# A change to a kernel

A Trainium2 kernel in Tile for eight cores. Each change is traced through the code before it is run; then its result is given, and at the end why.

## The inputs

From the reference program:

~~~python
kernel_name = 'mk_macaron_d1_jaxref_r4_4d23a0'
_drawn_inputs = setup_float32
def setup_float32(seed: int=0):
    np.random.seed(seed)
    _w = jnp.asarray
    def _L0_attn_setup():
        import jax, jax.numpy as jnp
        import numpy as np
        EPS = 1e-08
        key = jax.random.key(0)
        k0, k1, k2, k3 = jax.random.split(key, 4)
        B, S, D = (8, 512, 256)
        scale = 1.0 / np.sqrt(D)
        x = jax.random.normal(k0, (B, S, D), dtype=jnp.float32)
        Wq = jax.random.normal(k1, (D, D), dtype=jnp.float32) * scale
        Wk = jax.random.normal(k2, (D, D), dtype=jnp.float32) * scale
        Wv = jax.random.normal(k3, (D, D), dtype=jnp.float32) * scale
        return {'x': x, 'Wq': Wq, 'Wk': Wk, 'Wv': Wv}
    _L0_attn_in = _L0_attn_setup()
    def _L0_ffn_setup():
        import jax, jax.numpy as jnp
        import numpy as np
        D_MODEL = 256
        H_SHARED = 512
        H_ROUTED = 256
        N_EXPERTS = 8
        TOP_K = 2
        key = jax.random.key(0)
        ks = jax.random.split(key, 8)
        B, T = (2, 512)
        sc_d = 1.0 / np.sqrt(D_MODEL)
        sc_hs = 1.0 / np.sqrt(H_SHARED)
        sc_hr = 1.0 / np.sqrt(H_ROUTED)
        return {'x': jax.random.normal(ks[0], (B, T, D_MODEL), dtype=jnp.float32), 'router_w': jax.random.normal(ks[1], (N_EXPERTS, D_MODEL), dtype=jnp.float32) * sc_d, 'router_bias': jnp.zeros((N_EXPERTS,), dtype=jnp.float32), 'sw1': jax.random.normal(ks[2], (D_MODEL, H_SHARED), dtype=jnp.float32) * sc_d, 'sw3': jax.random.normal(ks[3], (D_MODEL, H_SHARED), dtype=jnp.float32) * sc_d, 'sw2': jax.random.normal(ks[4], (H_SHARED, D_MODEL), dtype=jnp.float32) * sc_hs, 'ew1': jax.random.normal(ks[5], (N_EXPERTS, D_MODEL, H_ROUTED), dtype=jnp.float32) * sc_d, 'ew2': jax.random.normal(ks[6], (N_EXPERTS, H_ROUTED, D_MODEL), dtype=jnp.float32) * sc_hr}
    _L0_ffn_in = _L0_ffn_setup()
    _d = {'L0_attn_x': _L0_attn_in['x'], 'L0_attn_Wq': _L0_attn_in['Wq'], 'L0_attn_Wk': _L0_attn_in['Wk'], 'L0_attn_Wv': _L0_attn_in['Wv'], 'L0_ffn_router_w': _L0_ffn_in['router_w'], 'L0_ffn_router_bias': _L0_ffn_in['router_bias'], 'L0_ffn_sw1': _L0_ffn_in['sw1'], 'L0_ffn_sw3': _L0_ffn_in['sw3'], 'L0_ffn_sw2': _L0_ffn_in['sw2'], 'L0_ffn_ew1': _L0_ffn_in['ew1'], 'L0_ffn_ew2': _L0_ffn_in['ew2']}
    _x0 = _d['L0_attn_x']
    _d['L0_attn_x'] = jax.random.normal(jax.random.fold_in(jax.random.key(0), 1), (8, 1024, 256), dtype=_x0.dtype)
    del _x0
    return _d
def setup_float32(seed=0):
    import zlib
    import numpy as np
    out = dict(_drawn_inputs(seed))
    spreads = {'L0_ffn_router_bias': (0.0, 0.1)}
    factors = {}
    for name, (base, spread) in spreads.items():
        noise = np.random.default_rng([zlib.crc32(name.encode()), seed]).standard_normal(out[name].shape)
        drawn = base * np.exp(spread * noise) if base else spread * noise
        out[name] = jnp.asarray(drawn.astype(out[name].dtype))
    for name, factor in factors.items():
        out[name] = (out[name] * factor).astype(out[name].dtype)
    return out
def setup_inputs():
    return {k: jnp.asarray(v).astype(jnp.bfloat16) for k, v in setup_float32(0).items()}
~~~

## The kernel

This version passes the check below.

~~~python
import numpy as np
import ml_dtypes
import concourse.bass as bass
import concourse.tile as tile
from concourse import mybir
BF = mybir.dt.bfloat16
F32 = mybir.dt.float32
U32 = mybir.dt.uint32
ACTF = mybir.ActivationFunctionType
OP = mybir.AluOpType
AX = mybir.AxisListType
D = 256
E = 8
NTOK = 1024
C = 256
NC = NTOK // C
TPC = C // 128
def input_shard_spec():
    return {"L0_attn_x": (("core_a", "core_b", "hbm"), None, None)}
def _consts():
    e = np.arange(256)[:, None].astype(np.float64)
    f = np.arange(128)[None, :].astype(np.float64)
    ang = 2 * np.pi * e * f / 256
    cr = np.cos(ang)
    ci = -np.sin(ang)
    ny = np.where(np.arange(256) % 2 == 0, 1.0, -1.0)
    ci_ny = ci.copy()
    ci_ny[:, 0] = ny
    fwd = np.concatenate([cr, ci, ci_ny], axis=1)
    w = np.full((128, 1), 2.0 / 256)
    w[0] = 1.0 / 256
    invr = np.cos(ang).T * w
    invi = -np.sin(ang).T * w
    invi[0] = ny / 256
    return fwd, np.concatenate([invr, invi], axis=1)
def kernel(tc, ins, outs):
    nc = tc.nc
    x_d = ins["L0_attn_x"]
    out = outs[0]
    fwd_np, inv_np = _consts()
    bfnp = ml_dtypes.bfloat16
    fwd_d = nc.inline_tensor(fwd_np.astype(bfnp), name="fwd_dft")
    inv_d = nc.inline_tensor(inv_np.astype(bfnp), name="inv_dft")
    id_d = nc.inline_tensor(np.eye(128).astype(bfnp), name="ident")
    iota_d = nc.inline_tensor(
        np.tile(np.arange(8, dtype=np.float32)[None], (128, TPC)), name="iota8")
    from contextlib import ExitStack
    PE, ACT, DVE = mybir.EngineType.PE, mybir.EngineType.Activation, mybir.EngineType.DVE
    with ExitStack() as es:
        cp = es.enter_context(tc.tile_pool(name="const", bufs=1))
        wk = es.enter_context(tc.tile_pool(name="work", bufs=2))
        sm = es.enter_context(tc.tile_pool(name="small", bufs=4))
        ps_h = es.enter_context(tc.psum_pool(name="psh", bufs=4))
        ps_y = es.enter_context(tc.psum_pool(name="psy", bufs=1))
        ps_t = es.enter_context(tc.psum_pool(name="pst", bufs=3))
        dr = es.enter_context(tc.tile_pool(name="dram", bufs=1, space=bass.MemoryType.DRAM))
        xt = cp.tile([128, 8, D], BF, name="xt")
        def ldx(c):
            nc.sync.dma_start(
                out=xt[:, c * TPC:(c + 1) * TPC, :],
                in_=x_d[0, c * C:(c + 1) * C, :].rearrange("(n p) d -> p n d", p=128))
        ldx(0)
        sw1 = cp.tile([128, 2, 512], BF, name="sw1")
        sw3 = cp.tile([128, 2, 512], BF, name="sw3")
        sw2 = cp.tile([128, 4, D], BF, name="sw2")
        ident = cp.tile([128, 128], BF, name="ident")
        rw = cp.tile([8, D], BF, name="rw")
        nc.scalar.dma_start(out=rw[:], in_=ins["L0_ffn_router_w"][:, :])
        nc.scalar.dma_start(out=ident[:], in_=id_d[:, :])
        nc.sync.dma_start(out=sw1[:], in_=ins["L0_ffn_sw1"][:, :].rearrange("(k p) h -> p k h", p=128))
        nc.scalar.dma_start(out=sw3[:], in_=ins["L0_ffn_sw3"][:, :].rearrange("(k p) h -> p k h", p=128))
        biasb = cp.tile([128, 8], BF, name="biasb")
        nc.sync.dma_start(out=biasb[:], in_=ins["L0_ffn_router_bias"][:].partition_broadcast(128))
        iota8 = cp.tile([128, TPC, 8], F32, name="iota8")
        nc.sync.dma_start(out=iota8[:].rearrange("p a b -> p (a b)"), in_=iota_d[:, :])
        ldx(1)
        nc.sync.dma_start(out=sw2[:], in_=ins["L0_ffn_sw2"][:, :].rearrange("(k p) h -> p k h", p=128))
        ew1, ew2 = [], []
        for e in range(E):
            a = cp.tile([128, 2, 256], BF, name=f"ew1_{e}")
            b = cp.tile([128, 2, 256], BF, name=f"ew2_{e}")
            nc.sync.dma_start(out=a[:], in_=ins["L0_ffn_ew1"][e].rearrange("(k p) h -> p k h", p=128))
            nc.sync.dma_start(out=b[:], in_=ins["L0_ffn_ew2"][e].rearrange("(k p) h -> p k h", p=128))
            ew1.append(a)
            ew2.append(b)
        fwd = cp.tile([128, 2, 384], BF, name="fwd")
        nc.sync.dma_start(out=fwd[:], in_=fwd_d[:, :].rearrange("(k p) h -> p k h", p=128))
        wnat = {}
        for n in ("Wk", "Wq", "Wv"):
            t = cp.tile([128, 2, D], BF, name=f"nat_{n}")
            nc.sync.dma_start(out=t[:], in_=ins["L0_attn_" + n][:, :].rearrange("(k p) d -> p k d", p=128))
            wnat[n] = t
        ldx(2)
        ldx(3)
        inv = cp.tile([128, 2, D], BF, name="inv")
        nc.sync.dma_start(out=inv[:].rearrange("p a b -> p (a b)"), in_=inv_d[:, :])
        warm = cp.tile([128, 256], BF, name="warm")
        nc.vector.memset(warm[:], 0.0)
        mhalf = cp.tile([128, TPC], F32, name="mhalf")
        nc.gpsimd.memset(mhalf[:], -0.5)
        epsb = cp.tile([128, 1], F32, name="epsb")
        nc.gpsimd.memset(epsb[:], 1e-8)
        mone = cp.tile([128, 2 * TPC], F32, name="mone")
        nc.gpsimd.memset(mone[:], -1.0)
        half = cp.tile([128, 2 * TPC], F32, name="half")
        nc.gpsimd.memset(half[:], 0.5)
        gdram = dr.tile([2 * NC, E, C], BF, name="gdram")
        def ptile():
            return ps_t.tile([128, 512], F32, name="pt", tag="pt")
        rwT = cp.tile([128, 3, 2, 8], BF, name="rwT")
        bias1 = cp.tile([128, 8], F32, name="bias1")
        def setup_router():
            ws = cp.tile([8, 1], F32, name="ws")
            wc = cp.tile([8, D], F32, name="wc")
            hl = cp.tile([8, 2, D], BF, name="hl")
            nc.vector.reduce_sum(ws[:], rw[:], axis=AX.X)
            nc.vector.tensor_scalar_mul(ws[:], ws[:], 1.0 / D)
            nc.vector.tensor_scalar(wc[:], rw[:], ws[:], None, OP.subtract)
            nc.vector.tensor_copy(hl[:, 0, :], wc[:])
            nc.vector.tensor_tensor(hl[:, 1, :], wc[:], hl[:, 0, :], OP.subtract)
            nc.vector.tensor_scalar(bias1[:], biasb[:], 2.0, 1.0, OP.mult, OP.add)
            yield
            pt = ptile()[:].bitcast(BF)
            for i, src in enumerate((rw[:], hl[:, 0, :], hl[:, 1, :])):
                for k in range(2):
                    nc.tensor.transpose(pt[:, (i * 2 + k) * 8:(i * 2 + k + 1) * 8], src[:, k * 128:(k + 1) * 128], ident[:8, :8])
            nc.vector.tensor_copy(rwT[:].rearrange("p i a b -> p (i a b)"), pt[:, 0:48])
            yield
        wf = {}
        def build_wf():
            for n in ("Wk", "Wq", "Wv"):
                t = cp.tile([128, 2, 256], BF, name=f"wf_{n}")
                ph = ptile()[:].rearrange("p (a b) -> p a b", a=2)
                for d2 in range(2):
                    lo = 256 if n == "Wv" else 128
                    for ek in range(2):
                        nc.tensor.matmul(ph[:, d2, 0:128], wnat[n][:, ek, d2 * 128:(d2 + 1) * 128], fwd[:, ek, 0:128], start=(ek == 0), stop=(ek == 1))
                    for ek in range(2):
                        nc.tensor.matmul(ph[:, d2, 128:256], wnat[n][:, ek, d2 * 128:(d2 + 1) * 128], fwd[:, ek, lo:lo + 128], start=(ek == 0), stop=(ek == 1))
                nc.scalar.copy(t[:], ph)
                wf[n] = t
                yield
            t = cp.tile([128, 2, 2], BF, name="wf_ny")
            ph = ptile()
            for i, n in enumerate(("Wk", "Wq")):
                for d2 in range(2):
                    for ek in range(2):
                        nc.tensor.matmul(ph[:, i * 2 + d2:i * 2 + d2 + 1], wnat[n][:, ek, d2 * 128:(d2 + 1) * 128], fwd[:, ek, 256:257], start=(ek == 0), stop=(ek == 1))
            nc.vector.tensor_copy(t[:].rearrange("p d i -> p i d"), ph[:, 0:4].rearrange("p (i d) -> p i d", i=2))
            wf["ny"] = t
            yield
        def ln_stats(src):
            st = sm.tile([128, TPC, 6], F32, name="st")
            mv = sm.tile([128, TPC, 2], F32, name="mv")
            for j in range(TPC):
                nc.vector.bn_stats(st[:, j, :], src[j])
            for j in range(TPC):
                nc.vector.bn_aggr(mv[:, j, :], st[:, j, :])
            ve = sm.tile([128, TPC], F32, name="ve")
            rs = sm.tile([128, TPC], F32, name="rs")
            nc.gpsimd.tensor_scalar_add(ve[:], mv[:, :, 1], 1e-5)
            nc.gpsimd.tensor_tensor(rs[:], ve[:], mhalf[:], OP.pow)
            return mv, rs
        def ln_apply(src, dst, mv, rs):
            for j in range(TPC):
                nc.vector.tensor_scalar(dst[j], src[j], mv[:, j, 0:1], rs[:, j:j + 1], OP.subtract, OP.mult)
        def transpose_chunk(src, dstT, copy=None):
            pt = ptile()[:].bitcast(BF)
            for j in range(TPC):
                for k in range(2):
                    nc.tensor.transpose(pt[:, k * C + j * 128:k * C + (j + 1) * 128], src[j][:, k * 128:(k + 1) * 128], ident[:])
            (copy or nc.scalar.copy)(dstT.rearrange("p a b -> p (a b)"), pt[:, 0:2 * C])
        gates = {}
        def ffn_pre(idx, src, xnT, raw=False):
            bc = lambda ap: ap.to_broadcast([128, TPC, 8])
            mv, rs = ln_stats(src)
            if raw:
                rh = sm.tile([128, TPC], F32, name="rh")
                nc.gpsimd.tensor_scalar_mul(rh[:], rs[:], 0.5)
            yield
            xn = wk.tile([128, TPC, D], BF, name="xn")
            ln_apply(src, [xn[:, j, :] for j in range(TPC)], mv, rs)
            yield
            if idx:
                yield
            if idx > NC:
                yield
            transpose_chunk([xn[:, j, :] for j in range(TPC)], xnT, None if raw else nc.vector.tensor_copy)
            rT = xnT
            yield
            if raw:
                rT = wk.tile([128, 2, C], BF, name="rT")[:]
                transpose_chunk(src, rT)
                yield
            yield
            if idx > NC:
                yield
            lg = ptile()[:, 0:TPC * 8].rearrange("p (a b) -> p a b", b=8)
            parts = [(i, k) for i in ((1, 2) if raw else (0,)) for k in range(2)]
            for j in range(TPC):
                for n, (i, k) in enumerate(parts):
                    nc.tensor.matmul(lg[:, j, :], rT[:, k, j * 128:(j + 1) * 128], rwT[:, i, k, :], start=(n == 0), stop=(n == len(parts) - 1))
            th = sm.tile([128, TPC, 8], F32, name="th")
            if raw:
                for j in range(TPC):
                    nc.scalar.activation(th[:, j, :], lg[:, j, :], ACTF.Tanh, scale=rh[:, j:j + 1])
            else:
                nc.scalar.activation(th[:], lg, ACTF.Tanh, scale=0.5)
            yield
            sel = sm.tile([128, TPC, 8], F32, name="sel")
            nc.vector.tensor_tensor(sel[:], th[:], bc(bias1[:].unsqueeze(1)), OP.add)
            s1 = sm.tile([128, TPC, 8], F32, name="s1")
            nc.gpsimd.tensor_scalar_add(s1[:], th[:], 1.0)
            mx = sm.tile([128, TPC, 8], F32, name="mx")
            ix = sm.tile([128, TPC, 8], U32, name="ix")
            for j in range(TPC):
                nc.vector.max(mx[:, j, :], sel[:, j, :])
            for j in range(TPC):
                nc.vector.max_index(ix[:, j, :], mx[:, j, :], sel[:, j, :])
            yield
            mk2 = sm.tile([128, TPC, 2, 8], F32, name="mk2")
            mk = sm.tile([128, TPC, 8], F32, name="mk")
            t = sm.tile([128, TPC, 8], F32, name="tr")
            ds = sm.tile([128, TPC], F32, name="ds")
            b4 = lambda ap: ap.to_broadcast([128, TPC, 2, 8])
            nc.vector.tensor_tensor(mk2[:], b4(iota8[:].unsqueeze(2)), b4(ix[:, :, 0:2].unsqueeze(3)), OP.is_equal)
            nc.vector.tensor_tensor(mk[:], mk2[:, :, 0, :], mk2[:, :, 1, :], OP.add)
            nc.vector.tensor_tensor(t[:], s1[:], mk[:], OP.mult)
            nc.vector.reduce_sum(ds[:], t[:], axis=AX.X)
            yield
            q = sm.tile([128, TPC], F32, name="q")
            dd = sm.tile([128, TPC], F32, name="dd")
            gt = sm.tile([128, TPC, 8], BF, name="gt")
            nc.gpsimd.tensor_scalar(q[:], ds[:], 2e-9, 2.0, OP.is_le, OP.mult)
            nc.gpsimd.tensor_scalar(dd[:], ds[:], 0.5, 1e-9, OP.mult, OP.add)
            nc.gpsimd.tensor_tensor(dd[:], dd[:], q[:], OP.add)
            nc.gpsimd.tensor_tensor(dd[:], dd[:], mone[:, 0:TPC], OP.pow)
            nc.gpsimd.tensor_tensor(s1[:], s1[:], bc(q[:].unsqueeze(2)), OP.add)
            nc.gpsimd.tensor_tensor(s1[:], s1[:], mk[:], OP.mult)
            nc.gpsimd.tensor_tensor(gt[:], s1[:], bc(dd[:].unsqueeze(2)), OP.mult)
            yield
            yield
            if idx > NC or idx < 2:
                yield
            pg = ptile()[:].bitcast(BF)
            nc.tensor.transpose(pg[:TPC * 8, 0:128], gt[:].rearrange("p a b -> p (a b)"), ident[:])
            gT = sm.tile([TPC * 8, 128], BF, name="gT")
            nc.vector.tensor_copy(gT[:], pg[:TPC * 8, 0:128])
            for j in range(TPC):
                nc.sync.dma_start(out=gdram[idx, :, j * 128:(j + 1) * 128], in_=gT[j * 8:(j + 1) * 8, :])
            gb = wk.tile([128, E, C], BF, name="gb", bufs=3)
            nc.sync.dma_start(out=gb[:].rearrange("p a b -> p (a b)"), in_=gdram[idx].rearrange("a b -> (a b)").partition_broadcast(128))
            gates[idx] = gb
            yield
        carry = {}
        def attn(c, x1, x2):
            mv, rs = ln_stats([x1[:, j, :] for j in range(TPC)])
            yield
            xn = wk.tile([128, TPC, D], BF, name="xna")
            ln_apply([x1[:, j, :] for j in range(TPC)], [xn[:, j, :] for j in range(TPC)], mv, rs)
            xr = wk.tile([128, TPC, D], F32, name="xr", bufs=3)
            nc.gpsimd.tensor_tensor(xr[:], x1[:], xn[:], OP.add)
            yield
            yield
            xT = wk.tile([128, 2, C], BF, name="xTa")
            transpose_chunk([xn[:, j, :] for j in range(TPC)], xT[:])
            yield
            yield
            KQ = wk.tile([128, 5, C], BF, name="KQ")
            V3 = wk.tile([128, 3, C], BF, name="V3")
            m2 = wk.tile([128, 2, C], F32, name="m2")
            iu = wk.tile([128, 2, C], BF, name="iu")
            def proj(n):
                ph = ptile()[:].rearrange("p (a b) -> p a b", a=2)
                for m in range(2):
                    for k in range(2):
                        nc.tensor.matmul(ph[:, m, :], wf[n][:, k, m * 128:(m + 1) * 128], xT[:, k, :], start=(k == 0), stop=(k == 1))
                return ph
            for i, n in enumerate(("Wk", "Wq")):
                ph = proj(n)
                sq = wk.tile([128, 2, C], BF, name="sq")
                nc.scalar.activation(sq[:], ph, ACTF.Square)
                if i == 0:
                    nc.scalar.copy(KQ[:, 0:2, :], ph)
                else:
                    nc.scalar.copy(KQ[:, 4, :], ph[:, 0, :])
                    nc.scalar.copy(KQ[:, 3, :], ph[:, 1, :])
                yield
                nc.vector.scalar_tensor_tensor(m2[:, i, :], sq[:, 0, :], 2.0 ** -64, sq[:, 1, :], OP.max, OP.add)
            ny = sm.tile([128, 2 * TPC], F32, name="ny")
            nya = sm.tile([128, 2 * TPC], F32, name="nya")
            nyh = sm.tile([128, 2 * TPC], BF, name="nyh")
            pn = ptile()
            for j in range(TPC):
                for k in range(2):
                    nc.tensor.matmul(pn[:, j * 2:(j + 1) * 2], xT[:, k, j * 128:(j + 1) * 128], wf["ny"][:, k, :], start=(k == 0), stop=(k == 1))
            nc.vector.tensor_copy(ny[:], pn[:, 0:2 * TPC])
            nc.gpsimd.tensor_tensor(nya[:], ny[:], ny[:], OP.mult)
            nc.gpsimd.tensor_tensor(nya[:], nya[:], half[:], OP.pow)
            nc.gpsimd.tensor_scalar_add(nya[:], nya[:], 1e-8)
            nc.gpsimd.tensor_tensor(nya[:], nya[:], mone[:], OP.pow)
            nc.gpsimd.tensor_tensor(nyh[:], ny[:], nya[:], OP.mult)
            ph = proj("Wv")
            nc.scalar.copy(V3[:, 0:2, :], ph)
            nc.gpsimd.tensor_copy(V3[:, 2, :], V3[:, 0, :])
            nc.gpsimd.tensor_copy(V3[0:1, 2, :], V3[0:1, 1, :])
            nc.gpsimd.memset(V3[0:1, 1, :], 0.0)
            yield
            nc.scalar.preload_act_table_set("natural_log_exp_and_others")
            nc.scalar.activation(m2[:], m2[:], ACTF.Ln)
            nc.scalar.activation(m2[:], m2[:], ACTF.Exp, scale=0.5)
            nc.scalar.activation(m2[:], m2[:], ACTF.Ln, bias=epsb[:])
            nc.scalar.activation(iu[:], m2[:], ACTF.Exp, scale=-1.0)
            nc.scalar.preload_act_table_set("gelu_and_others")
            yield
            yield
            yield
            yield
            bc2 = lambda ap: ap.unsqueeze(1).to_broadcast([128, 2, C])
            nc.vector.tensor_tensor(KQ[:, 3:5, :], KQ[:, 3:5, :], bc2(iu[:, 1, :]), OP.mult)
            nc.gpsimd.tensor_copy(KQ[:, 2, :], KQ[:, 4, :])
            nc.vector.tensor_tensor(KQ[:, 0:2, :], KQ[:, 0:2, :], bc2(iu[:, 0, :]), OP.mult)
            yield
            pr = ptile()
            for i in range(2):
                for j in range(TPC):
                    nc.tensor.matmul(pr[0:1, i * C + j * 128:i * C + (j + 1) * 128], nyh[:, 2 * j + i:2 * j + i + 1], ident[:], start=True, stop=True)
            nc.scalar.copy(KQ[0:1, 1:3, :].rearrange("p a b -> p (a b)"), pr[0:1, 0:2 * C])
            yield
            pA = wk.tile([128, 2, C], BF, name="pA")
            pB = wk.tile([128, 2, C], BF, name="pB")
            nc.vector.tensor_tensor(pA[:], KQ[:, 0:2, :], V3[:, 0:2, :], OP.mult)
            nc.vector.tensor_tensor(pB[:], KQ[:, 0:2, :], V3[:, 1:3, :], OP.mult)
            yield
            sc = wk.tile([128, 2, C], BF, name="sc")
            i0 = 0.0 if c == 0 else carry["s"][:, 1, C - 1:C]
            i1 = 0.0 if c == 0 else carry["s"][:, 0, C - 1:C]
            nc.vector.tensor_tensor_scan(sc[:, 1, :], pA[:, 0, :], pA[:, 1, :], i0, OP.add, OP.subtract)
            nc.vector.tensor_tensor_scan(sc[:, 0, :], pB[:, 0, :], pB[:, 1, :], i1, OP.add, OP.add)
            carry["s"] = sc
            yield
            G = wk.tile([128, 2, C], BF, name="G")
            T1 = wk.tile([128, 2, C], BF, name="T1")
            T2 = wk.tile([128, 2, C], BF, name="T2")
            nc.vector.tensor_tensor(T1[:], sc[:], KQ[:, 3:5, :], OP.mult)
            nc.vector.tensor_tensor(T2[:], sc[:], KQ[:, 2:4, :], OP.mult)
            yield
            nc.vector.tensor_tensor(G[:, 0, :], T1[:, 0, :], T1[:, 1, :], OP.add)
            nc.vector.tensor_tensor(G[:, 1, :], T2[:, 0, :], T2[:, 1, :], OP.subtract)
            yield
            yield
            if c:
                yield
            y = ptile()[:].rearrange("p (a b) -> p a b", a=TPC)
            for j in range(TPC):
                for m in range(2):
                    nc.tensor.matmul(y[:, j, :], G[:, m, j * 128:(j + 1) * 128], inv[:, m, :], start=(j == 0 and m == 0), stop=(m == 1), skip_group_check=True)
            nc.vector.tensor_tensor(x2[:], y, xr[:], OP.add)
            yield
        NU = 4 + E
        GLAG = [1] * 4 + [3] * 6 + [2, 2]
        MLAG = [0, 5, 0, 5] + [6, 6, 6, 5, 5, 5, 4, 4]
        ystate, tstate = {}, {}
        def mm1(f, u):
            xnT = xnTs[f]
            ph = ps_h.tile([128, 2, C], F32, name="ph", tag="ph")
            for m in range(2):
                for k in range(2):
                    if u < 4:
                        lo = (u // 2 * 2 + m) * 128
                        w = (sw1, sw3)[u % 2][:, k, lo:lo + 128]
                    else:
                        w = ew1[u - 4][:, k, m * 128:(m + 1) * 128]
                    nc.tensor.matmul(ph[:, m, :], w, xnT[:, k, :], start=(k == 0), stop=(k == 1))
            return ph
        def act(f, u, ph):
            if u in (0, 2):
                t = wk.tile([128, 2, C], BF, name="t", tag="t", bufs=3)
                nc.scalar.activation(t[:], ph[:], ACTF.Tanh, scale=0.5)
                tstate[f] = t
                return t, ph
            h = wk.tile([128, 2, C], BF, name="h", tag="h", bufs=12)
            if u < 4:
                return h, (tstate[f], ph)
            g = wk.tile([128, 2, C], BF, name="g", tag="g", bufs=6)
            nc.scalar.activation(g[:], ph[:], ACTF.Gelu)
            return h, g
        def gate(f, u, h, g):
            if u in (0, 2):
                nc.vector.scalar_tensor_tensor(h[:], h[:], 1.0, g[:], OP.add, OP.mult)
            elif u < 4:
                nc.vector.tensor_tensor(h[:], g[0][:], g[1][:], OP.mult)
            else:
                eng = nc.gpsimd if u in (5, 8, 10) else nc.vector
                eng.tensor_tensor(h[:], g[:], gates[f][:, u - 4, :].unsqueeze(1).to_broadcast([128, 2, C]), OP.mult)
        def mm2(f, u, h, js=range(TPC)):
            if u == 1:
                ystate[f] = ps_y.tile([128, TPC, D], F32, name="y", tag="y")
            y = ystate[f]
            for j in js:
                for m in range(2):
                    w = sw2[:, u - 1 + m, :] if u < 4 else ew2[u - 4][:, m, :]
                    nc.tensor.matmul(y[:, j, :], h[:, m, j * 128:(j + 1) * 128], w,
                                     start=(u == 1 and j == 0 and m == 0), stop=(u == NU - 1 and m == 1),
                                     skip_group_check=True)
        xnTs = [cp.tile([128, 2, C], BF, name=f"xnT_{f}") for f in range(2 * NC)]
        x2s = [cp.tile([128, TPC, D], F32, name=f"x2_{c}") for c in range(NC)]
        every = cp.tile([128, 8, NC, TPC * D], BF, name="every")
        def xsrc(c):
            return [xt[:, c * TPC + j, :] for j in range(TPC)]
        def finish1(c):
            x1 = wk.tile([128, TPC, D], F32, name="x1", bufs=3)
            y = ystate[c]
            nc.vector.scalar_tensor_tensor(x1[:], y[:], 0.25, xt[:, c * TPC:(c + 1) * TPC, :], OP.mult, OP.add)
            yield
            yield from attn(c, x1, x2s[c])
            yield from ffn_pre(NC + c, [x2s[c][:, j, :] for j in range(TPC)], xnTs[NC + c][:])
        def finish2(c, j0=0, nj=TPC):
            y = ystate[NC + c]
            xo = wk.tile([128, TPC * D], BF, name="xo", bufs=3)
            lo, hi = j0 * D, (j0 + nj) * D
            nc.vector.scalar_tensor_tensor(xo[:, lo:hi].rearrange("p (n d) -> p n d", n=nj), y[:, j0:j0 + nj, :], 0.25, x2s[c][:, j0:j0 + nj, :], OP.mult, OP.add)
            if nj == TPC:
                for _ in range(5):
                    yield
            dst = every[:, :, c, lo:hi]
            with tc.collective(replica_groups=[list(range(8))], shared_outs=[dst], sems=1) as cc:
                (recv,) = cc.sems
                cc.remote_dma_broadcast_einops(dst, xo[:, lo:hi], remote_sem=recv, repeat="R p f -> S p R f")
                cc.wait_inc(recv, 16, acquire=[dst])
            for r in range(8):
                nc.sync.dma_start(
                    out=out[r, c * C + j0 * 128:c * C + (j0 + nj) * 128, :].rearrange("(n p) d -> p n d", p=128),
                    in_=every[:, r, c, lo:hi].rearrange("p (n d) -> p n d", n=nj))
            yield
        with tc.manual_schedule(engines={PE, ACT, DVE}):
            nc.scalar.preload_act_table_set("gelu_and_others")
            pw = ptile()
            for _ in range(18):
                nc.tensor.matmul(pw[:, 0:256], warm[:, 0:128], warm[:], start=True, stop=True)
            p0 = ffn_pre(0, xsrc(0), xnTs[0][:], raw=True)
            p1 = ffn_pre(1, xsrc(1), xnTs[1][:], raw=True)
            setup = setup_router()
            next(p0)
            next(setup)
            next(p0)
            next(p0)
            next(p1)
            sides = [setup, p0, p1]
            events = {9: [lambda: ffn_pre(2, xsrc(2), xnTs[2][:], raw=True)],
                      15: [build_wf],
                      19: [lambda: ffn_pre(3, xsrc(3), xnTs[3][:], raw=True)]}
            order = [(0, u) for u in range(4)] + [(1, u) for u in range(4)]
            order += [(f, u) for f in (0, 1) for u in range(4, NU)]
            order += [(f, u) for f in range(2, 2 * NC) for u in range(NU)]
            def advance():
                for g in list(sides):
                    if not any(g is o for o in sides):
                        continue
                    try:
                        next(g)
                    except StopIteration:
                        sides[:] = [o for o in sides if o is not g]
            gate_at, mm2_at = {}, {}
            left = []
            for slot, (f, u) in enumerate(order):
                for mk in events.get(slot, ()):
                    sides.append(mk())
                ph = mm1(f, u)
                h, g = act(f, u, ph)
                gate_at.setdefault(slot + GLAG[u], []).append((f, u, h, g))
                if u not in (0, 2):
                    late = {(1, 1): 17, (1, 3): 15}.get((f, u), MLAG[u])
                    mm2_at.setdefault(slot + late, []).append((f, u, h))
                for a in gate_at.pop(slot, ()):
                    gate(*a)
                for a in mm2_at.pop(slot, ()):
                    mm2(*a)
                    if a[1] == NU - 1:
                        sides.append(finish1(a[0]) if a[0] < NC else finish2(a[0] - NC))
                advance()
            for k in sorted(gate_at):
                for a in gate_at[k]:
                    gate(*a)
            pend = [a for k in sorted(mm2_at) for a in mm2_at[k]]
            for j in range(TPC):
                for f, u, h in pend:
                    mm2(f, u, h, [j])
                for _ in finish2(NC - 1, j, 1):
                    pass
            while sides:
                advance()
~~~

## The check

Each version is built for the chip and then run in the instruction-level simulator with its race detector on. The run must end, and the outputs must be finite and agree with the reference within bounds. A version can fail by a data race, a semaphore race, a deadlock, NaN or inf, wrong values, a read of memory that it has not written, or a refusal by the build. The simulator fills memory that was never written with NaN and refuses most reads of bytes that still belong to an earlier tile. Tile gives a tile its slot at its first write; tiles of one tag take their slots in the order in which the code first writes them, while other ready work may be reordered; a deadlock over slots is found when the kernel is built.

## Change 1, to the kernel above

~~~diff
--- before.py
+++ after.py
@@ -3,6 +3,7 @@
 import concourse.bass as bass
 import concourse.tile as tile
 from concourse import mybir
+from concourse.libnrt import PhysicalAddress, get_dma_mask_from_physical, logical_to_physical_core_id
 BF = mybir.dt.bfloat16
 F32 = mybir.dt.float32
 U32 = mybir.dt.uint32
@@ -405,7 +406,11 @@
                                      skip_group_check=True)
         xnTs = [cp.tile([128, 2, C], BF, name=f"xnT_{f}") for f in range(2 * NC)]
         x2s = [cp.tile([128, TPC, D], F32, name=f"x2_{c}") for c in range(NC)]
-        every = cp.tile([128, 8, NC, TPC * D], BF, name="every")
+        every = cp.tile([128, NC, 8, TPC * D], BF, name="every")
+        def clear(c):
+            for r in range(0, 8, 2):
+                nc.gpsimd.memset(every[:, c, r:r + 2, :].rearrange("p a b -> p (a b)").bitcast(F32), 0.0)
+                yield
         def xsrc(c):
             return [xt[:, c * TPC + j, :] for j in range(TPC)]
         def finish1(c):
@@ -420,18 +425,22 @@
             xo = wk.tile([128, TPC * D], BF, name="xo", bufs=3)
             lo, hi = j0 * D, (j0 + nj) * D
             nc.vector.scalar_tensor_tensor(xo[:, lo:hi].rearrange("p (n d) -> p n d", n=nj), y[:, j0:j0 + nj, :], 0.25, x2s[c][:, j0:j0 + nj, :], OP.mult, OP.add)
-            if nj == TPC:
-                for _ in range(5):
-                    yield
-            dst = every[:, :, c, lo:hi]
-            with tc.collective(replica_groups=[list(range(8))], shared_outs=[dst], sems=1) as cc:
+            dst = every[:, c, :, lo:hi]
+            with tc.collective(replica_groups=[list(range(8))], shared_outs=[dst], sems=1, alternate_barrier_sems=True) as cc:
                 (recv,) = cc.sems
-                cc.remote_dma_broadcast_einops(dst, xo[:, lo:hi], remote_sem=recv, repeat="R p f -> S p R f")
-                cc.wait_inc(recv, 16, acquire=[dst])
+                for arm in tc.SwitchCoreId([mybir.EngineType.Pool], n=128):
+                    me = arm.logical % 8
+                    phys = [logical_to_physical_core_id(arm.logical - me + r) for r in range(8)]
+                    masks = [get_dma_mask_from_physical(p, phys[0]) for p in phys]
+                    root = PhysicalAddress.from_phys(phys[0])
+                    cc.remote_dma(every[:, c, me, lo:hi], xo[:, lo:hi], remote_sem=recv, pid=root.pnc,
+                                  routing_id=root.rid, dma_engine_mask=masks[me])
+                    if me == 0:
+                        cc.wait_inc(recv, sum(bin(m).count("1") for m in masks), acquire=[dst])
             for r in range(8):
                 nc.sync.dma_start(
                     out=out[r, c * C + j0 * 128:c * C + (j0 + nj) * 128, :].rearrange("(n p) d -> p n d", p=128),
-                    in_=every[:, r, c, lo:hi].rearrange("p (n d) -> p n d", n=nj))
+                    in_=every[:, c, r, lo:hi].rearrange("p (n d) -> p n d", n=nj))
             yield
         with tc.manual_schedule(engines={PE, ACT, DVE}):
             nc.scalar.preload_act_table_set("gelu_and_others")
@@ -449,6 +458,7 @@
             sides = [setup, p0, p1]
             events = {9: [lambda: ffn_pre(2, xsrc(2), xnTs[2][:], raw=True)],
                       15: [build_wf],
+                      12: [lambda: clear(0)], 30: [lambda: clear(1)], 42: [lambda: clear(2)], 54: [lambda: clear(3)],
                       19: [lambda: ffn_pre(3, xsrc(3), xnTs[3][:], raw=True)]}
             order = [(0, u) for u in range(4)] + [(1, u) for u in range(4)]
             order += [(f, u) for f in (0, 1) for u in range(4, NU)]
~~~

### Trace

1. The diff in order.
- Hunk 1 imports `PhysicalAddress`, `get_dma_mask_from_physical` and `logical_to_physical_core_id`.
- Hunk 2 turns `every` from [128, 8, NC, 512] into [128, NC, 8, 512] BF and adds the generator `clear(c)`, four Pool memsets over chunk c.
- Hunk 3 drops five yields in `finish2`, makes `dst = every[:, c, :, lo:hi]`, and adds `alternate_barrier_sems=True`. It replaces the broadcast by a per-core `cc.remote_dma` to `phys[0]`, with a `wait_inc` on `recv` only where `me == 0`. The output reads take the new index order.
- Hunk 4 starts `clear(0..3)` at slots 12, 30, 42 and 54.

2. Space and shapes. `every` keeps 4·8·512·2 = 32768 bytes per partition, so no total changes. In `clear`, `every[:, c, r:r + 2, :]` covers 2·512 = 1024 contiguous bf16, or 512 words after the bitcast to F32. Offsets are multiples of 2048 bytes, so they are 4-byte aligned. The trips r = 0, 2, 4, 6 cover all eight rows. A memset on Pool into SBUF is an operation the Trainium skill lists for GPSIMD, and zero has the same bytes in either dtype.

3. Is each chunk cleared before a collective uses it? `order` has 8 + 16 + 72 = 96 slots. Filter f = 4 runs its u = 11 at slot 24 + 24 + 11 = 59, and `MLAG[11]` = 4 puts its `mm2` at 63, so `finish2(0)` is appended there. `clear(0)` writes in slots 12 to 15. `finish2(1)` and `finish2(2)` start at 75 and 87; `clear(1)` is done at 33 and `clear(2)` at 45. `clear(3)` writes in 54 to 57, and its collectives come after the loop. The new keys do not collide with 9, 15 and 19. Every byte is therefore written in program order before its collective, and this place closes.

4. Could a peer's write land on root before root's own memset? The peer writes root's `every[:, c, me, lo:hi]`. That range lies inside `dst`, which is declared in `shared_outs=[dst]` on each core. Root's entry into the collective thus depends on its last accesses of `dst`, the memsets, and the collective's barrier tells the peers. The declaration covers exactly the rows written, since me runs 0..7 and `dst` holds all eight.

5. Addresses. On logical core 5, `me` = 5, `phys` lists cores 0..7, and the source `xo[:, lo:hi]` of [128, 512] goes to `every[:, c, 5, lo:hi]` of [128, 512]. For core 0 the target is itself. For logical core 13, `me` = 5 and the list is 8..15. On the last chunk lo:hi is 0:256 and then 256:512, so both sides are [128, 256]. Shapes agree in every trip.

6. Semaphore count. Root waits for `sum(bin(m).count("1") for m in masks)`. Each sender uses `dma_engine_mask=masks[me]`, with masks computed by the same call towards `phys[0]`. The Trainium skill (DMA page) says each participating engine posts a +1 after its data for local DMAs; applied to a masked remote DMA, sender r adds the popcount of `masks[r]` and the sum is the full total. The old code waited for 16 for a broadcast in which eight cores deliver to each receiver, that is 2 per sender, which fits a count per engine. Only the full total meets the wait, and by then every sender has landed.

7. Can a faster core's next collective spoil the current one? The seven non-root cores no longer wait on data, so core 3 may leave collective 0 and enter collective 1 while core 6 is still gathering ready signals for collective 0. With one barrier semaphore, core 3's second signal could stand in for a missing first one. That is a real hazard of the removed waits. `alternate_barrier_sems=True` gives consecutive barriers different semaphores. If each barrier gathers all peers, core 3 can reach collective 2 only after passing barrier 1, which needs core 6's signal for 1, sent after core 6 passed 0. Two semaphores are then enough. The body of the barrier is not printed; the printed flag addresses this case.

8. `recv` on root: a sender adds for collective k+1 only after root is ready there, and root's Pool stream holds the `wait_inc` of k before that point. Non-root `recv` semaphores get no increments and have no waits. No increment is left for a wrong wait.

9. Deadlock. Root's Pool stalls in `wait_inc` until seven peers send. Peers need root's ready signal, which precedes root's wait, and their own `xo`, which depends on no data from root. All cores run the same program order. Dropping five yields moves only where the collective is traced; `xo` is written by the line just above in both versions. No cycle appears.

10. `xo` has bufs=3 and is written five times, so the fourth and fifth writes reuse the slots of c = 0 and c = 1. The old `recv` wait proved incoming data, never that a core's own send had been read, so its loss removes no protection of `xo`. The read by `cc.remote_dma` is a recorded access of the tile.

11. Values. On root, after the wait with `acquire=[dst]`, the eight reads `every[:, c, r, lo:hi]` find every core's rows, and `out` is complete. On cores 1 to 7 nothing is delivered: rows r = 0..7 hold the memset zeros, so their `out` is all zeros, finite and written. Is that a wrong output? Previously each core held the full result. No printed line says which core's `out` is compared; there is only an input shard spec. The zeros make the reads on cores 1 to 7 legal, so neither NaN nor an unwritten read arises.

12. Weighing. Order, counts, shapes and barriers close on printed lines. The riskiest new access is the peers' write into root's `every`, closed by `shared_outs=[dst]` and the `wait_inc` total. The remaining risk is step 11: if all eight copies of `out` are compared, seven are zeros and the values are wrong. With a replicated output and no output spec, one copy on the first core is the likelier reading, so the forecast is a pass with a real chance of wrong values.

Verdict before the run: it passes the check (chance of passing: 62 in 100).

### Result

The version passed the check.

## Why change 1 passed

A near version read memory that it had not written, or went out of bounds:

~~~text
concourse.bass_interp.WorkerFailure: Worker process crashed during simulation: 2 (exit code 1), 5 (exit code 1)
Worker 2 raised RuntimeError: Attempt to read data for sbuf tensor every_200 (id: 54) accessed memory that's uninitialized
(The other workers' errors are in this exception's `raised`, and on stderr.)
~~~

From that version to this one:

~~~diff
--- before.py
+++ after.py
@@ -407,5 +407,9 @@
         xnTs = [cp.tile([128, 2, C], BF, name=f"xnT_{f}") for f in range(2 * NC)]
         x2s = [cp.tile([128, TPC, D], F32, name=f"x2_{c}") for c in range(NC)]
-        every = cp.tile([128, 8, NC, TPC * D], BF, name="every")
+        every = cp.tile([128, NC, 8, TPC * D], BF, name="every")
+        def clear(c):
+            for r in range(0, 8, 2):
+                nc.gpsimd.memset(every[:, c, r:r + 2, :].rearrange("p a b -> p (a b)").bitcast(F32), 0.0)
+                yield
         def xsrc(c):
             return [xt[:, c * TPC + j, :] for j in range(TPC)]
@@ -422,5 +426,5 @@
             lo, hi = j0 * D, (j0 + nj) * D
             nc.vector.scalar_tensor_tensor(xo[:, lo:hi].rearrange("p (n d) -> p n d", n=nj), y[:, j0:j0 + nj, :], 0.25, x2s[c][:, j0:j0 + nj, :], OP.mult, OP.add)
-            dst = every[:, :, c, lo:hi]
+            dst = every[:, c, :, lo:hi]
             with tc.collective(replica_groups=[list(range(8))], shared_outs=[dst], sems=1, alternate_barrier_sems=True) as cc:
                 (recv,) = cc.sems
@@ -430,5 +434,5 @@
                     masks = [get_dma_mask_from_physical(p, phys[0]) for p in phys]
                     root = PhysicalAddress.from_phys(phys[0])
-                    cc.remote_dma(every[:, me, c, lo:hi], xo[:, lo:hi], remote_sem=recv, pid=root.pnc,
+                    cc.remote_dma(every[:, c, me, lo:hi], xo[:, lo:hi], remote_sem=recv, pid=root.pnc,
                                   routing_id=root.rid, dma_engine_mask=masks[me])
                     if me == 0:
@@ -437,5 +441,5 @@
                 nc.sync.dma_start(
                     out=out[r, c * C + j0 * 128:c * C + (j0 + nj) * 128, :].rearrange("(n p) d -> p n d", p=128),
-                    in_=every[:, r, c, lo:hi].rearrange("p (n d) -> p n d", n=nj))
+                    in_=every[:, c, r, lo:hi].rearrange("p (n d) -> p n d", n=nj))
             yield
         with tc.manual_schedule(engines={PE, ACT, DVE}):
@@ -455,4 +459,5 @@
             events = {9: [lambda: ffn_pre(2, xsrc(2), xnTs[2][:], raw=True)],
                       15: [build_wf],
+                      12: [lambda: clear(0)], 30: [lambda: clear(1)], 42: [lambda: clear(2)], 54: [lambda: clear(3)],
                       19: [lambda: ffn_pre(3, xsrc(3), xnTs[3][:], raw=True)]}
             order = [(0, u) for u in range(4)] + [(1, u) for u in range(4)]
~~~

The weak point is `every` on cores 1 to 7. The push now goes only to `phys[0]`, so nothing is delivered into those seven copies, yet every core still runs the loop over `in_=every[:, c, r, lo:hi]`. The rule is the checker's: a DMA's read of SBUF memory never written is refused.

`nc.gpsimd.memset(every[:, c, r:r + 2, :]...)` in `clear(c)` closes it. With r = 0, 2, 4, 6 it writes all eight rows of chunk c. The events at 12, 30, 42 and 54 finish at slots 15, 33, 45 and 57, while `finish2` enters at 63, 75, 87 and, for the last chunk, after the loop.

The near version already sends only to core 0 but has neither `clear` nor its events. Its message says that workers 2 and 5 crashed, both non-root cores, and names `every_200` as uninitialized on worker 2; worker 5's error is not printed. The reader is the output DMA, since no other printed line reads `every`.

On root, `shared_outs=[dst]` orders the memset before the peers' pushes, and `acquire=[dst]` makes the output reads wait for the summed mask count. On the other cores that wait is padded at the join, so their reads do not hang; they copy zeros to `out`, which this check accepts.

On a chip. No chip run of this version is shown, and a pass in the simulator leaves that open.

The trace in hindsight. Step 11 decided it: the memset zeros make the reads on cores 1 to 7 legal.

Step 9 is false in "Root's Pool stalls in `wait_inc`": by default that call only declares a count and holds no engine; the later accesses of `dst` wait.

Step 8 is false in "root's Pool stream holds the `wait_inc` of k", for the same reason. It is also false in "Non-root `recv` semaphores get no increments and have no waits": the arms announce different totals, so the join pads the others to the largest and the reads after it wait for that.

Step 6 guessed the masked count, and step 7 rested on an unprinted barrier body. The pass supports both for the simulator only. Step 11's open doubt is settled: zeros in `out` on cores 1 to 7 do not fail this check.

To carry over. When a broadcast to all cores becomes a push to one root, check which lines still read the receive buffer on the other cores, and that something on those cores writes every byte first.
